# A change to a kernel

A Trainium2 kernel in raw Bass. Each change is traced through the code before it is run; then its result is given, and at the end why.

## The inputs

From the reference program:

~~~python
kernel_name = 'mk_prb_d1_jaxref_r8_b2efb3'
~~~

The reference program's inputs, by name, type and shape:

~~~text
L0_attn_x: float32 [8, 1024, 128]
L0_attn_ln_w: float32 [128]
L0_attn_ln_b: float32 [128]
L0_attn_W_in: float32 [772, 128]
L0_attn_conv_w: float32 [512, 4]
L0_attn_conv_b: float32 [512]
L0_attn_dt_bias: float32 [4]
L0_attn_A_log: float32 [4]
L0_attn_D: float32 [4]
L0_attn_rms_w: float32 [256]
L0_attn_W_out: float32 [128, 256]
L0_ffn_kernel_router_DE: float32 [128, 8]
L0_ffn_kernel_gating_EDF: float32 [8, 128, 256]
L0_ffn_kernel_up_EDF: float32 [8, 128, 256]
L0_ffn_kernel_down_EFD: float32 [8, 256, 128]
~~~

## The kernel

This version passes the check below. Parts that the changes do not touch are left out, as marked.

~~~python
from contextlib import ExitStack
import concourse.bass as bass
from concourse import mybir
F32 = mybir.dt.float32
F32R = mybir.dt.float32r
BF16 = mybir.dt.bfloat16
I32 = mybir.dt.int32
ALU = mybir.AluOpType
ACT = mybir.ActivationFunctionType
AX = mybir.AxisListType.X
P = 128
NB, SEQ, D = 8, 1024, 128
NT = NB * SEQ // P
NH, HD = 4, 64
DI = NH * HD
NS = 128
CONV = DI + 2 * NS
TAPS = 4
PADW = 4
SW = SEQ + PADW
GT = 512
GC = GT // P
NG = NB * SEQ // GT
SC = SEQ // P
NCT = CONV // P
NAT = NCT + DI // P
XT0, BT, CT, ZT0 = 0, 2, 3, 4
ORDER = (BT, CT, XT0, XT0 + 1, ZT0, ZT0 + 1)
HALO = TAPS - 1
E, F = 8, 256
K = 2
ROUTE = E + NH
PS = 2 * P
MP = K * NT * P // PS + E
ROW = D + 4
R = 4
TURN0, TURN1 = 2, MP // R
EPS = 1e-5
EXP_FLOOR = -104.0
MASKED = -1.0e30
def program(nc, x, ln_w, ln_b, w_in_t, w_dt, conv_w, conv_b, dt_bias, a_log, d_skip, rms_w, w_out_t,
            router, gate_w, up_w, down_w, out):
    ctx = ExitStack()
    with ctx:
        def sb(name, shape, dt=F32):
            return ctx.enter_context(nc.sbuf_tensor(name, shape, dt))
        def sem(name):
            return ctx.enter_context(nc.semaphore(name))
        bank = [ctx.enter_context(nc.psum_tensor(f"bank{i}", [P, 512], F32)) for i in range(8)]
        slots_d = nc.dram_tensor("slots_d", (MP * PS, ROW), F32, kind="Internal").ap()
        moe_d = nc.dram_tensor("moe_d", (K * NT * P, D), F32, kind="Internal").ap()
        cs_d = nc.dram_tensor("cs_d", (2, NT * NH * P), F32, kind="Internal").ap()
        ncs_d = nc.dram_tensor("ncs_d", (2 * NH, NT, P), F32, kind="Internal").ap()
# ... lines 54 to 91 left out
        l_sb = sb("l_sb", [P, 2, NH * P])
        m_sb = sb("m_sb", [P, 2, NH * P])
        xdt = sb("xdt", [P, 2, DI])
        xde = sb("xde", [P, 2, DI])
# ... lines 96 to 111 left out
        route_sb = raw[:, 2064:2064 + NT * ROUTE].rearrange("p (t c) -> p t c", c=ROUTE)
        xn2 = [m_sb[:, u, :] for u in range(2)]
        xt_g = [l_sb[:, u, :] for u in range(2)]
        te = [v.rearrange("p (t e) -> p t e", e=E) for v in
              [act[:, 3072 + i * 512:3072 + (i + 1) * 512] for i in range(6)]
              + [m_sb[:, 0, :], m_sb[:, 1, :], xde[:, :, :].rearrange("p a n -> p (a n)")]]
        th = [act[:, i * 256:(i + 1) * 256].rearrange("p (t h) -> p t h", h=NH) for i in range(6)]
        tv = [small[:, i * NT:(i + 1) * NT] for i in range(10)]
# ... lines 120 to 130 left out
        ddr0 = raw[:, 1440:1440 + 2 * NH * P // 2]
        ym = [raw[:, r * 2 * D:(r + 1) * 2 * D] for r in range(R)]
        ht = [raw[:, (2 * R + u * 4) * P:(2 * R + u * 4 + 4) * P] for u in range(2)]
        gu_raw = [raw[:, i * 1024:(i + 1) * 1024] for i in range(3)] + [act[:, 0:1024]]
        gu_hi, gu_lo = xw_hi[:, 0:E * 2 * F], xw_lo[:, 0:E * 2 * F]
# ... lines 136 to 162 left out
        (dd_done, l_done, front_done, b_done, m_done, xdt_done, xde_done, mid_done, yo_done, y_done, keep_done,
         state_done, yt_done, skip_done, gate_done, sq_done, o_done, o_kept, row_done, xn_done) = (sem(n) for n in (
            "dd_done", "l_done", "front_done", "b_done", "m_done", "xdt_done", "xde_done", "mid_done", "yo_done",
            "y_done", "keep_done", "state_done", "yt_done", "skip_done", "gate_done", "sq_done", "o_done", "o_kept",
            "row_done", "xn_done"))
        (xt_done, xts_done, gu_done, silu_m, h_done, ht_done, hts_done, id_done, out_done, ym_done) = (
            sem(n) for n in ("xt_done", "xts_done", "gu_done", "silu_m", "h_done", "ht_done", "hts_done", "id_done",
                             "out_done", "ym_done"))
        gu_hi_done, gu_lo_done, xhi_done = sem("gu_hi_done"), sem("gu_lo_done"), sem("xhi_done")
        ms_done, rms_sq, rms_done, resid_done, place_free, moe_sum, total_done = (sem(n) for n in (
            "ms_done", "rms_sq", "rms_done", "resid_done", "place_free", "moe_sum", "total_done"))
        def by_head(t):
            return t.rearrange("p (h c) -> p h c", h=NH)
        def tile_ix(nn):
            return bass.ds(nn, 1)
        def per_head(t, nn):
            return t[:, tile_ix(nn), :].rearrange("p a h -> p (a h)").unsqueeze(2).broadcast_to([P, NH, HD])
        block = ctx.enter_context(nc.Block())
        def over_sequences(eng, body):
            body(0)
            with eng.Fori(1, NB - 1) as b:
                body(b)
            body(NB - 1)
        def over_pairs(eng, stages, beside=()):
            def turn(m, checked):
                for r in range(R):
                    for fn, lag in stages:
                        if not checked or 0 <= m * R + r - lag < MP:
                            fn(m + (r - lag) // R, (r - lag) % R)
                    if not checked:
                        for fn in beside:
                            fn(m - TURN0, r)
            lags = [lag for _, lag in stages]
            assert (TURN1 - TURN0) * R == NT and 0 <= min(lags) and max(lags) <= R
            for m in range(TURN0):
                turn(m, True)
            with eng.Fori(TURN0, TURN1) as m:
                turn(m, False)
            for m in range(TURN1, -(-(MP + max(lags)) // R)):
                turn(m, True)
        def is_first(m):
            return isinstance(m, int) and m <= 0
        def is_last(b):
            return isinstance(b, int) and b == NB - 1
        def group_act(g):
            return act[:, (g % 2) * NAT * GT:(g % 2 + 1) * NAT * GT].rearrange("p (t n) -> p t n", n=GT)
        def in_group(j):
            return slice((j % GC) * P, (j % GC + 1) * P)
        @block.sync
        def _(sp):
# ... lines 213 to 235 left out
            def dd_loads(b):
                for i in range(SC // 2):
                    if not (is_first(b) and i < 2):
                        sp.wait_ge(dd_done, b * SC + 2 * i - 2)
                    n = b * SC + 2 * i
                    sp.dma_start(dd_l[0:8, i % 2, :, :].bitcast(F32), ncs_d[:, bass.ds(n, 2), :])\
                        .then_inc(ld_dd[i % 2], 16)
                    sp.dma_start(dd_r[8:10, i % 2, :].bitcast(F32), cs_d[:, bass.ds(n * NH * P, 2 * NH * P)])\
                        .then_inc(ld_dd[i % 2], 16)
            over_sequences(sp, dd_loads)
            def gate_up_load(dst, e, n, signal):
                for g, w in enumerate((gate_w, up_w)):
                    sp.dma_start(dst.rearrange("p (e g f) -> p e g f", e=n, g=2)[:, :, g, :],
                                 w[e:e + n].rearrange("e d f -> d e f")).then_inc(signal, 16)
# ... lines 250 to 258 left out
            def slot_load(m, r):
                if not is_first(m):
                    sp.wait_ge(id_done, (m - 1) * R + r + 1)
                sp.dma_start(rows[:, r, :, :], slots_d[bass.ds((m * R + r) * PS, PS), :]
                             .rearrange("(p c) v -> p c v", c=2)).then_inc(ld_slot[r], 16)
            def load_again(m, r):
                sp.wait_ge(place_free, m * R + r + 1)
                sp.dma_start(x_again[r], x[:, tile_ix(m * R + r), :].rearrange("p a d -> p (a d)"))\
                    .then_inc(ld_again[r], 16)
# ... lines 268 to 283 left out
        def _(pool):
            n = [0]
            def chain(ins):
                n[0] += 1
                ins.then_inc(pool_chain, 1)
                pool.wait_ge(pool_chain, n[0])
# ... lines 290 to 317 left out
            def inputs_to_end(nn, u):
                pool.wait_ge(xdt_done, nn + 1)
                nc.gpsimd.tensor_tensor(by_head(xde[:, u, :]), by_head(xdt[:, u, :]), per_head(e_end, nn),
                                        ALU.mult).then_inc(xde_done, 1)
            def prepare_rows(b, j):
                nn, r = b * SC + j, j % R
                if not (is_first(b) and j < R):
                    pool.wait_ge(slots_done, 1)
                    pool.wait_ge(scat[r], 16 * K * (b * 2 + j // R))
# ... lines 327 to 329 left out
                                      slot_i[:, tile_ix(nn), :].rearrange("p a k -> p (a k)")).then_inc(row_done, 1)
                pool.wait_ge(xn_done, nn + 1)
                pool.sem_inc(scatters, 1)
                nc.gpsimd.tensor_copy(rows[:, r, 1, 0:D], rows[:, r, 0, 0:D]).then_inc(row_done, 1)
                pool.wait_ge(row_done, 3 * (nn + 1))
                pool.sem_inc(scatters, 1)
            def scatter(r, c):
                nc.gpsimd.indirect_dma_start(
                    out=slots_d, out_offset=bass.IndirectOffsetOnAxis(ap=slot_st[:, r, c:c + 1], axis=0),
                    in_=rows[:, r, c, :], in_offset=None).then_inc(scat[r], 16)
            def sequence(b):
                for j in range(SC):
                    nn = b * SC + j
                    if j:
                        pool.wait_ge(state_done, nn)
                        nc.gpsimd.tensor_tensor(by_head(state_k[:, :]), by_head(state[:, :]),
                                                per_head(e_tot, nn), ALU.mult).then_inc(keep_done, 1)
                    prepare_rows(b, j)
                    scatter(j % R, 0)
                    if not (is_last(b) and j == SC - 1):
                        inputs_to_end(nn + 1, (j + 1) % 2)
                    scatter(j % R, 1)
            inputs_to_end(0, 0)
            over_sequences(pool, sequence)
            def moe_scatter(m, r):
                pool.wait_ge(id_done, m * R + r + 1)
                pool.wait_ge(ym_done, m * R + r + 1)
                pool.sem_inc(scatters, 1)
                for c in range(2):
                    nc.gpsimd.indirect_dma_start(
                        out=moe_d, out_offset=bass.IndirectOffsetOnAxis(ap=slot_st[:, r, c:c + 1], axis=0),
                        in_=ym[r][:, c * D:(c + 1) * D], in_offset=None,
                        bounds_check=K * NT * P - 1, oob_is_err=False).then_inc(st_moe[r], 16)
            over_pairs(pool, [(moe_scatter, 0)])
            for k in range(7):
                pool.wait_ge(ld_sum[k], 32)
                nc.gpsimd.tensor_tensor(y_ch[k % 4][0], y_ch[k % 4][0], y_ch[k % 4][1], ALU.add).then_inc(moe_sum, 1)
        @block.scalar
        def _(act_e):
            A = nc.scalar.activation
            n = [0]
            def chain(ins):
                n[0] += 1
                ins.then_inc(act_chain, 1)
                act_e.wait_ge(act_chain, n[0])
            act_e.wait_ge(var_done, 1)
            A(t_b, t_a, ACT.Sqrt).then_inc(sq_r1, 1)
            act_e.wait_ge(q_done, 1)
            A(sq2, q_in, ACT.Sqrt).then_inc(sq_q, 1)
            act_e.wait_ge(ld_w, 16 * 12)
            A(a_pos, alog_in, ACT.Exp).then_inc(a_exp, 1)
            act_e.wait_ge(w_ln_done, 1)
            A(w_hi[:, :], w_ln, ACT.Copy).then_inc(w_hi_done, 1)
            for i in range(2):
                A(wo_sb[:, i, :], wo_raw[:, i, :], ACT.Copy, scale=rms_c[:, i:i + 1]).then_inc(w_hi_done, 1)
            def group(it):
                for u in range(2):
                    g = it * 2 + u
                    act_e.wait_ge(a_tp, g + 1)
                    if not is_first(it):
                        act_e.wait_ge(a_rt, g - 1)
                        act_e.wait_ge(a_lo, g - 1)
                    A(xt_g[u], bank[u][:, :], ACT.Copy).then_inc(a_xt, 1)
                    act_e.wait_ge(sq_q, 1)
                    act_e.wait_ge(a_xt, g + 1)
                    A(xw_hi[:, bass.ds(it * SW + PADW + u * GT, GT)], xt_g[u], ACT.Copy).then_inc(a_hi, 1)
            group(0)
            with act_e.Fori(1, NB) as it:
                group(it)
            act_e.wait_ge(dabs, 1)
            A(th[2], th[1], ACT.Exp, scale=-1.0).then_inc(dexp, 1)
            act_e.wait_ge(cs_copied, 2)
            A(e_cs[:, :, :], cs_sb[:, :, :], ACT.Exp).then_inc(e_done, 1)
            A(e_tot[:, :, :], th[5], ACT.Exp).then_inc(e_done, 1)
            act_e.wait_ge(dsub_done, 1)
            A(e_end[:, :, :], th[3], ACT.Exp).then_inc(e_done, 1)
            def keep_proj(g6, i, par):
                act_e.wait_ge(proj_ps, g6 + i + 1)
                t = ORDER[i]
                A(proj[:, t, HALO:] if t < NCT else group_act(par)[:, t, :], bank[0][:, :], ACT.Identity,
                  bias=proj_b[:, t:t + 1]).then_inc(proj_done, 1)
            def tap0(g6, i, par):
                act_e.wait_ge(proj_done, g6 + i + 1)
                t = ORDER[i]
                A(group_act(par)[:, t, :], proj[:, t, HALO:], ACT.Identity, bias=cb_c[:, t:t + 1],
                  scale=taps[:, t, HALO:]).then_inc(tap0_done, 1)
            def halo(g, par):
                src = proj[:, :, GT:] if par else xw_hi[:, 0:HALO].bitcast(F32).unsqueeze(1).broadcast_to([P, NCT, HALO])
                A(proj[:, :, 0:HALO], src, ACT.Copy).then_inc(halo_done, 1)
                act_e.wait_ge(halo_done, g + 1)
            def silu(g, par):
                act_e.wait_ge(taps_done, (g + 1) * NCT * HALO)
                act_e.wait_ge(proj_done, (g + 1) * NAT)
                conv, gate = (act[:, (par * NAT + t) * GT:(par * NAT + t + n) * GT]
                              for t, n in ((0, NCT), (NCT, NAT - NCT)))
                A(conv, conv, ACT.Silu).then_inc(silu_done, 1)
                A(gate, gate, ACT.Silu).then_inc(gate_silu, 1)
            def decays(nn, u):
                act_e.wait_ge(dd_done, nn + 1)
                A(l_sb[:, u, :], bank[2][:, :], ACT.Exp).then_inc(l_done, 1)
            act_e.wait_ge(e_done, 3)
            halo(0, 0)
            for i in range(NAT):
                keep_proj(0, i, 0)
                if i < NCT:
                    tap0(0, i, 0)
            act_e.wait_ge(gap_done, 1)
            A(te[3], te[1], ACT.Exp).then_inc(gap_exp, 1)
            act_e.wait_ge(top2_done, 1)
            A(tv[4], tv[3], ACT.Exp).then_inc(top2_exp, 1)
            silu(0, 0)
            decays(0, 0)
            act_e.wait_ge(dp_done, 1)
            A(tv[7], tv[6], ACT.Exp).then_inc(dp_exp, 1)
            act_e.wait_ge(norm_done, 2)
            act_e.wait_ge(st_zero, 16 * 8)
            act_e.wait_ge(slots_done, 1)
            def row(nn, r, uses):
                act_e.wait_ge(norm_done, 2)
                if uses is not None:
                    act_e.wait_ge(scat[r], 16 * K * uses)
                t = tile_ix(nn)
                A(rows[:, r, 0, 0:D], x_sb[:, t, :].rearrange("p a d -> p (a d)"), ACT.Identity,
                  bias=nmr1[:, t], scale=r1[:, t]).then_inc(xn_done, 1)
            def keep_out(nn):
                act_e.wait_ge(norm_done, 2)
                act_e.wait_ge(o_done, nn + 1)
                act_e.wait_ge(xn_done, nn + 1)
                A(x_sb[:, tile_ix(nn), :].rearrange("p a d -> p (a d)"), bank[7][:, 0:D], ACT.Copy)
                A(ssq[:, tile_ix(nn)], bank[7][:, D:D + 1], ACT.Copy).then_inc(o_kept, 1)
            def square(nn, u):
                act_e.wait_ge(gate_done, nn + 1)
                A(sq[:, u, :], yg[:, u, :], ACT.Square).then_inc(sq_done, 1)
            def sequence(b):
                first, last = is_first(b), is_last(b)
                for j in range(SC):
                    nn, q, g = b * SC + j, j % GC, j // GC
                    more = not (last and g == 1)
                    nxt, g6 = b * 2 + g + 1, (b * 2 + g + 1) * NAT
                    if not (first and j < 4):
                        keep_out(nn - 4)
                    if not (last and j == SC - 1):
                        decays(nn + 1, (j + 1) % 2)
                    row(nn, j % R, None if first and j < R else b * 2 + j // R)
                    if more and q == 0:
                        halo(nxt, 1 - g)
                    if more and q < 3:
                        keep_proj(g6, 2 * q, 1 - g)
                    if more and q == 0:
                        tap0(g6, 0, 1 - g)
                    if more and q == 3:
                        silu(nxt, 1 - g)
                    if not (first and j < 2):
                        square(nn - 2, j % 2)
                    if more and q == 1:
                        tap0(g6, 2, 1 - g)
                    if more and q < 3:
                        keep_proj(g6, 2 * q + 1, 1 - g)
                    if more and q < 2:
                        tap0(g6, 2 * q + 1, 1 - g)
                    if last and g == 1 and q:
                        weights_high(q - 1)
            def weights_high(i):
                if i < 3:
                    act_e.wait_ge(ld_moe_w, 32)
                else:
                    act_e.wait_ge(ld_moe_w2, 48)
                A(gu_hi[:, i * 1024:(i + 1) * 1024], gu_raw[i], ACT.Copy).then_inc(gu_hi_done, 1)
            over_sequences(act_e, sequence)
            weights_high(3)
            keep_out(NT - 4)
            keep_out(NT - 3)
            for n_ in (NT - 2, NT - 1):
                square(n_, n_ % 2)
            for n_ in (NT - 2, NT - 1):
                keep_out(n_)
            act_e.wait_ge(ms_done, 1)
            A(t_b, t_a, ACT.Sqrt).then_inc(rms_sq, 1)
            def silu_pair(m, r):
                act_e.wait_ge(gu_done, m * R + r + 1)
                for c in range(2):
                    a = A(l_sb[:, r % 2, c * F:(c + 1) * F], bank[2 + 2 * (r % 2) + c][:, 0:F], ACT.Silu)
                a.then_inc(silu_m, 1)
            def hidden_keep(m, r):
                act_e.wait_ge(ht_done, m * R + r + 1)
                A(ht[r % 2], bank[6 + r % 2][:, :], ACT.Copy).then_inc(hts_done, 1)
            def y_keep(m, r):
                if isinstance(m, int) and m * R + r == MP - 1:
                    act_e.wait_ge(id_done, MP)
                act_e.wait_ge(out_done, m * R + r + 1)
                A(ym[r], bank[1][:, 0:2 * D], ACT.Copy).then_inc(ym_done, 1)
            def residual(m, r):
                act_e.wait_ge(rms_done, 1)
                act_e.wait_ge(ld_again[r], 16 * (m + 1))
                t = tile_ix(m * R + r)
                A(x_again[r], x_again[r], ACT.Identity, bias=nmr1[:, t], scale=r12[:, t]).then_inc(resid_done, 1)
            over_pairs(act_e, [(y_keep, 4), (silu_pair, 1), (hidden_keep, 2)], [residual])
        @block.tensor
        def _(pe):
            mm = nc.tensor.matmul
            def turn_x(it, u):
                g = it * 2 + u
                if not is_first(it):
                    pe.wait_ge(a_xt, g - 1)
                pe.wait_ge(a_xn, g * 4 + 4)
                for i in range(4):
                    tp = nc.tensor.transpose(bank[u][:, i * P:(i + 1) * P], xn2[u][:, i * P:(i + 1) * P], ident[:, :])
                tp.then_inc(a_tp, 1)
            def route(it, u):
                g = it * 2 + u
                pe.wait_ge(a_xt, g + 1)
                if not is_first(it):
                    pe.wait_ge(a_rs, g - 1)
                for i in range(4):
                    rt = mm(bank[4 + u][:, i * ROUTE:(i + 1) * ROUTE], xt_g[u][:, i * P:(i + 1) * P], rdt_w[:, :],
                            start=True, stop=True)
                rt.then_inc(a_rt, 1)
            pe.wait_ge(consts, 2)
            turn_x(0, 0)
            turn_x(0, 1)
            pe.wait_ge(lnb_done, 1)
            mm(bank[7][:, 0:NH], lnb_b[:, :], wdt_sb[:, :], start=True, stop=True)
            for t in range(NAT):
                c = slice(DI + t * P, DI + (t + 1) * P) if t < NCT else slice((t - NCT) * P, (t - NCT + 1) * P)
                m = mm(bank[7][:, NH + t:NH + t + 1], w_raw[:, c], lnb_c, start=True, stop=True)
            m.then_inc(dtb_ps, 1)
            pe.wait_ge(wdt_done, 1)
            route(0, 0)
            with pe.Fori(1, NB) as it:
                turn_x(it, 0)
                route(it - 1, 1)
                turn_x(it, 1)
                route(it, 0)
            route(NB - 1, 1)
            pe.wait_ge(adt_done, 1)
            adt = th[4].rearrange("p t h -> p (t h)")
            mm(bank[7][:, 0:256], upper[:, :], adt, start=True, stop=True)
            mm(bank[7][:, 256:512], ones[:, :], adt, start=True, stop=True).then_inc(cs_ps, 1)
            pe.wait_ge(cs_copied, 2)
            csf = cs_sb[:, :, :].rearrange("p t h -> p (t h)")
            nc.tensor.transpose(bank[6][:, 0:P], csf[:, 0:P], ident[:, :])
            nc.tensor.transpose(bank[6][:, P:2 * P], csf[:, P:2 * P], ident[:, :]).then_inc(csT_ps, 1)
            pe.wait_ge(wdve_done, 1)
            pe.wait_ge(w_hi_done, 3)
            for done in (a_hi, a_xt, a_rs):
                pe.wait_ge(done, NG)
            pe.wait_ge(a_lo, NG)
            def project(b, half, g6, i):
                if not (isinstance(g6, int) and g6 + i < 1):
                    pe.wait_ge(proj_done, g6 + i)
                t = ORDER[i]
                c = slice(DI + t * P, DI + (t + 1) * P) if t < NCT else slice((t - NCT) * P, (t - NCT + 1) * P)
                for a, (w, v) in enumerate(((w_hi, xw_hi), (w_hi, xw_lo), (w_lo, xw_hi))):
                    m = mm(bank[0][:, :], w[:, c], v[:, bass.ds(b * SW + PADW + half * GT, GT)], start=(a == 0),
                           stop=(a == 2))
                m.then_inc(proj_ps, 1)
            def exponents(b, j):
                nn, pr, o = b * SC + j, (j // 2) % 2, j % 2
                pe.wait_ge(ld_dd[pr], 32 * (b * 2 + j // 4 + 1))
                if not (is_first(b) and j < 1):
                    pe.wait_ge(l_done, nn)
                mm(bank[2][:, :], dd_l[:, pr, o, :], dd_r[:, pr, o * NH * P:(o + 1) * NH * P], start=True, stop=False)
                mm(bank[2][:, :], ident_b[:, :], mask_b[:, :].unsqueeze(1).broadcast_to([P, NH, P]),
                   start=False, stop=True).then_inc(dd_done, 1)
            def front(b, j):
                if j % GC == 0:
                    pe.wait_ge(silu_done, b * 2 + j // GC + 1)
                ab, cs, fb = group_act(j // GC), in_group(j), bank[3 + j % 2]
                mm(fb[:, 0:P], ab[:, BT, cs], ab[:, CT, cs], start=True, stop=True)
                for i, t in enumerate((XT0, XT0 + 1, BT)):
                    tp = nc.tensor.transpose(fb[:, (i + 1) * P:(i + 2) * P], ab[:, t, cs], ident[:, :])
                tp.then_inc(front_done, 1)
            def middle(b, j):
                nn, u = b * SC + j, j % 2
                if is_first(b) and j < 1:
                    pe.wait_ge(m_done, 1)
                else:
                    pe.wait_ge(y_done, nn)
                pe.wait_ge(xde_done, nn + 1)
                for h in range(NH):
                    mm(bank[5][:, h * HD:(h + 1) * HD], m_sb[:, u, h * P:(h + 1) * P],
                       xdt[:, u, h * HD:(h + 1) * HD], start=True, stop=True)
                if j:
                    mm(bank[5][:, DI:2 * DI], group_act(j // GC)[:, CT, in_group(j)], state[:, :], start=True, stop=True)
                mm(bank[6][:, 0:DI], b_sb[:, u, :], xde[:, u, :], start=True, stop=True).then_inc(mid_done, 1)
            def turn_y(nn, u, early):
                pe.wait_ge(y_done, nn + 1)
                if not early:
                    pe.wait_ge(skip_done, nn)
                for c in range(2):
                    tp = nc.tensor.transpose(bank[1][:, c * P:(c + 1) * P], y_sb[:, u, c * P:(c + 1) * P], ident[:, :])
                tp.then_inc(yt_done, 1)
            def project_out(nn, u, early):
                pe.wait_ge(sq_done, nn + 1)
                if not early:
                    pe.wait_ge(o_kept, nn)
                for c in range(2):
                    mm(bank[7][:, 0:D], yg[:, u, c * P:(c + 1) * P], wo_sb[:, c, :], start=(c == 0), stop=(c == 1))
                for c in range(2):
                    m = mm(bank[7][:, D:D + 1], sq[:, u, c * P:(c + 1) * P], ones[:, 0:1], start=(c == 0),
                           stop=(c == 1))
                m.then_inc(o_done, 1)
            pe.wait_ge(e_done, 2)
            pe.wait_ge(csp_done, 4)
            for i in range(NAT):
                project(0, 0, 0, i)
            pe.wait_ge(oh_done, 1)
            ohf = oh_b.rearrange("p t e -> p (t e)")
            mm(bank[4][:, :], strict_b[:, :], ohf, start=True, stop=True)
            mm(bank[5][:, :], ones_b[:, :], ohf, start=True, stop=True).then_inc(rank_ps, 1)
            exponents(0, 0)
            front(0, 0)
            pe.wait_ge(slots_done, 1)
            def sequence(b):
                first, last = is_first(b), is_last(b)
                for j in range(SC):
                    nn, q, g = b * SC + j, j % GC, j // GC
                    ahead = not (last and j == SC - 1)
                    more = not (last and g == 1) and q < 3
                    nxt = (b if g == 0 else b + 1), 1 - g, (b * 2 + g + 1) * NAT
                    if ahead:
                        exponents(b, j + 1)
                    if ahead and q < 3:
                        front(b, j + 1)
                    if more:
                        project(*nxt, 2 * q)
                    if not (first and j < 3):
                        project_out(nn - 3, (j - 3) % 2, first and j < 4)
                    middle(b, j)
                    if not (first and j < 1):
                        turn_y(nn - 1, (j - 1) % 2, first and j < 2)
                    if more:
                        project(*nxt, 2 * q + 1)
                    if ahead and q == 3:
                        front(b, j + 1)
            over_sequences(pe, sequence)
            project_out(NT - 3, (NT - 3) % 2, False)
            turn_y(NT - 1, (NT - 1) % 2, False)
            project_out(NT - 2, (NT - 2) % 2, False)
            project_out(NT - 1, (NT - 1) % 2, False)
            pe.wait_ge(o_kept, NT)
            pe.wait_ge(gu_lo_done, 1)
            pe.wait_ge(eid_done, 1)
            def expert(m, r):
                return pe.value_load(eid[0:1, bass.ds(m * R + r, 1)], min_val=0, max_val=E - 1)
            def gate_up(m, r):
                ex = expert(m, r)
                pe.wait_ge(xts_done, m * R + r + 1)
                for c in range(2):
                    for a, (xs, w) in enumerate(((x_hi, gu_hi), (x_hi, gu_lo), (x_lo, gu_hi))):
                        gu = mm(bank[2 + 2 * (r % 2) + c][:, :], xs[:, r % 2, c * P:(c + 1) * P],
                                w[:, bass.ds(ex * (2 * F), 2 * F)], start=(a == 0), stop=(a == 2))
                gu.then_inc(gu_done, 1)
            def turn_x(m, r):
                pe.wait_ge(ld_slot[r], 16 * (m + 1))
                for c in range(2):
                    tp = nc.tensor.transpose(bank[0][:, c * P:(c + 1) * P], rows[:, r, c, 0:D], ident[:, :])
                tp.then_inc(xt_done, 1)
            def turn_h(m, r):
                pe.wait_ge(h_done, m * R + r + 1)
                for i in range(4):
                    tp = nc.tensor.transpose(bank[6 + r % 2][:, i * P:(i + 1) * P], m_sb[:, r % 2, i * P:(i + 1) * P],
                                             ident[:, :])
                tp.then_inc(ht_done, 1)
            def down(m, r):
                ex = expert(m, r)
                pe.wait_ge(hts_done, m * R + r + 1)
                if not (is_first(m) and r < 1):
                    pe.wait_ge(ym_done, m * R + r)
                for c in range(2):
                    for f in range(2):
                        o = mm(bank[1][:, c * D:(c + 1) * D], ht[r % 2][:, (2 * c + f) * P:(2 * c + f + 1) * P],
                               dn_sb[:, bass.ds(ex * (2 * D) + f * D, D)], start=(f == 0), stop=(f == 1))
                o.then_inc(out_done, 1)
            over_pairs(pe, [(gate_up, 1), (turn_x, 0), (turn_h, 2), (down, 3)])
        @block.vector
        def _(dve):
            V = nc.vector
            n = [0]
            def chain(ins):
                n[0] += 1
                ins.then_inc(dve_chain, 1)
                dve.wait_ge(dve_chain, n[0])
            for t in (xw_hi, xw_lo):
                V.memset(t[:, :].rearrange("p (b s) -> p b s", b=NB)[:, :, 0:PADW].bitcast(F32), 0.0)
            V.memset(dd_l[:, :, :, :].bitcast(F32), 1.0)
            for t in range(NT):
                if t % 8 == 0:
                    dve.wait_ge(ld_x[t // 8], 16)
                st = V.bn_stats(stats[:, t, :], x_sb[:, t, :])
            chain(st)
            me, mo, ve, vo = (stats[:, :, i] for i in (1, 4, 2, 5))
            chain(V.tensor_tensor(mean, me, mo, ALU.add))
            chain(V.tensor_scalar(nm, mean, -0.5, None, ALU.mult))
            chain(V.tensor_tensor(t_a, me, mo, ALU.subtract))
            chain(V.tensor_tensor(t_a, t_a, t_a, ALU.mult))
            chain(V.tensor_tensor(var, ve, vo, ALU.add))
            chain(V.scalar_tensor_tensor(out=var, in0=t_a, scalar=float(D // 4), in1=var, op0=ALU.mult, op1=ALU.add))
            chain(V.tensor_scalar(var, var, 1.0 / D, None, ALU.mult))
            V.tensor_scalar(t_a, var, EPS, None, ALU.add).then_inc(var_done, 1)
            dve.wait_ge(sq_r1, 1)
            chain(V.reciprocal(r1, t_b))
            chain(V.tensor_tensor(t_b, r1, r1, ALU.mult))
            chain(V.tensor_tensor(t_b, t_b, var, ALU.mult))
            V.tensor_scalar(q_in, t_b, EPS, None, ALU.add).then_inc(q_done, 1)
            dve.wait_ge(sq_q, 1)
            chain(V.reciprocal(r12, sq2))
            V.tensor_tensor(nmr1, nm, r1, ALU.mult).then_inc(norm_done, 1)
            V.tensor_tensor(r12, r12, r1, ALU.mult).then_inc(norm_done, 1)
            dve.wait_ge(norm_done, 2)
            def norm_group(it, u):
                g = it * 2 + u
                if not is_first(it):
                    dve.wait_ge(a_tp, g - 1)
                for i in range(4):
                    t = bass.ds(it * 8 + u * 4 + i, 1)
                    V.tensor_scalar(xn2[u][:, i * P:(i + 1) * P], x_sb[:, t, :].rearrange("p a d -> p (a d)"),
                                    nm[:, t], r12[:, t], ALU.add, ALU.mult).then_inc(a_xn, 1)
            norm_group(0, 0)
            norm_group(0, 1)
            dve.wait_ge(ld_w, 16 * 12)
            chain(V.memset(lnb_b[:, :], 1.0))
            V.tensor_scalar(lnb_b[:, :], lnb_b[:, :], lnb_c, None, ALU.mult).then_inc(lnb_done, 1)
            V.tensor_scalar(rdt_w[:, E:ROUTE], wdt_sb[:, :], lnw_c, None, ALU.mult).then_inc(wdt_done, 1)
            V.tensor_scalar(w_ln, w_raw, lnw_c, None, ALU.mult).then_inc(w_ln_done, 1)
            dve.wait_ge(a_exp, 1)
            chain(V.tensor_scalar(a_neg, a_pos, -1.0, None, ALU.mult))
            dve.wait_ge(dtb_ps, 1)
            V.tensor_copy(proj_b[:, :], bank[7][:, NH:NH + NAT])
            chain(V.tensor_tensor(dtb, dtb_in, bank[7][:, 0:NH], ALU.add))
            dve.wait_ge(w_hi_done, 3)
            chain(V.tensor_tensor(w_lo[:, :], w_ln, w_hi[:, :].bitcast(F32), ALU.subtract))
            dve.wait_ge(consts, 2)
            for i in range(2):
                for a in range(2):
                    last = V.tensor_copy(dd_r[0:8, i, a * NH * P:(a + 1) * NH * P], ddr0[0:8, :])
            last.then_inc(wdve_done, 1)
            V.tensor_copy(rev, rev_i)
            V.tensor_copy(iota_f, iota_r)
            V.tensor_copy(meta[:, :, 0, 0], tokid)
            chain(V.tensor_copy(meta[:, :, 1, 0], tokid))
            chain(V.tensor_scalar(meta[:, :, 1, 0], meta[:, :, 1, 0], float(NT * P), None, ALU.add))
            def low_part(it, u):
                g = it * 2 + u
                dve.wait_ge(a_hi, g + 1)
                c = bass.ds(it * SW + PADW + u * GT, GT)
                V.tensor_tensor(xw_lo[:, c], xt_g[u], xw_hi[:, c].bitcast(F32), ALU.subtract).then_inc(a_lo, 1)
                dve.wait_ge(a_rt, g + 1)
                V.tensor_copy(route_sb[:, bass.ds(g * 4, 4), :],
                              bank[4 + u][:, 0:4 * ROUTE].rearrange("p (t c) -> p t c", c=ROUTE)).then_inc(a_rs, 1)
            with dve.Fori(1, NB) as it:
                for u in range(2):
                    norm_group(it, u)
                    low_part(it - 1, u)
            low_part(NB - 1, 0)
            low_part(NB - 1, 1)
            dve.wait_ge(a_rs, NG)
            def over_tok(c):
                return c.unsqueeze(1).broadcast_to([P, NT, NH])
            chain(V.tensor_tensor(th[0], route_sb[:, :, E:ROUTE], over_tok(dtb), ALU.add))
            V.scalar_tensor_tensor(out=th[1], in0=th[0], scalar=-1.0, in1=th[0], op0=ALU.mult, op1=ALU.max)\
                .then_inc(dabs, 1)
            dve.wait_ge(dexp, 1)
            chain(V.tensor_scalar(th[3], th[2], 2.0, None, ALU.add))
            chain(V.reciprocal(th[3], th[3]))
            chain(V.tensor_tensor(th[2], th[2], th[3], ALU.mult))
            chain(V.tensor_tensor(th[3], th[2], th[2], ALU.mult))
            chain(V.tensor_scalar(th[5], th[3], 1.0 / 17, None, ALU.mult))
            for c in (15, 13, 11, 9, 7, 5, 3):
                chain(V.scalar_tensor_tensor(out=th[5], in0=th[5], scalar=1.0 / c, in1=th[3], op0=ALU.add,
                                             op1=ALU.mult))
            chain(V.scalar_tensor_tensor(out=th[5], in0=th[5], scalar=1.0, in1=th[2], op0=ALU.add, op1=ALU.mult))
            chain(V.tensor_scalar(th[0], th[0], 0.0, None, ALU.max))
            chain(V.scalar_tensor_tensor(out=dts[:, :, :], in0=th[5], scalar=2.0, in1=th[0], op0=ALU.mult,
                                         op1=ALU.add))
            V.tensor_tensor(th[4], dts[:, :, :], over_tok(a_neg), ALU.mult).then_inc(adt_done, 1)
            dve.wait_ge(cs_ps, 1)
            V.tensor_copy(cs_sb[:, :, :], bank[7][:, 0:256].rearrange("p (t h) -> p t h", h=NH))\
                .then_inc(cs_copied, 1)
            V.tensor_copy(th[5], bank[7][:, 256:512].rearrange("p (t h) -> p t h", h=NH)).then_inc(cs_copied, 1)
            dve.wait_ge(cs_copied, 2)
            chain(V.tensor_tensor(th[3], th[5], cs_sb[:, :, :], ALU.subtract))
            V.tensor_scalar(th[3], th[3], 0.0, None, ALU.min).then_inc(dsub_done, 1)
            dve.wait_ge(csT_ps, 1)
            tp = bank[6][:, 0:2 * P].rearrange("p (k l) -> p k l", k=2)
            hi, lo, nhi, nlo = (csp[:, i, :, :] for i in range(4))
            V.tensor_copy(hi, tp).then_inc(csp_done, 1)
            dve.wait_ge(csp_done, 1)
            V.tensor_tensor(lo, tp, hi.bitcast(F32), ALU.subtract).then_inc(csp_done, 1)
            dve.wait_ge(csp_done, 2)
            V.tensor_scalar(nhi, hi.bitcast(F32), -1.0, None, ALU.mult).then_inc(csp_done, 1)
            V.tensor_scalar(nlo, lo.bitcast(F32), -1.0, None, ALU.mult).then_inc(csp_done, 1)
            def other_taps(g, par, lo, hi):
                for n_ in range(lo, hi):
                    i, k = divmod(n_, HALO)
                    t = ORDER[i]
                    if k:
                        dve.wait_ge(taps_done, g * NCT * HALO + n_)
                    else:
                        dve.wait_ge(tap0_done, g * NCT + i + 1)
                    V.scalar_tensor_tensor(out=group_act(par)[:, t, :], in0=proj[:, t, k:k + GT],
                                           scalar=taps[:, t, k:k + 1], in1=group_act(par)[:, t, :],
                                           op0=ALU.mult, op1=ALU.add).then_inc(taps_done, 1)
            def over_e(c):
                return c.unsqueeze(2).broadcast_to([P, NT, E])
            def over_t(c):
                return c.unsqueeze(1).broadcast_to([P, NT, E])
            lg, gap, pick, ex, oh0, gap2, oh1, pos, cnt = te
            chain(V.tensor_tensor(lg, route_sb[:, :, 0:E], over_e(sq2), ALU.mult))
            chain(V.tensor_reduce(tv[0], lg, AX, ALU.max))
            chain(V.tensor_tensor(gap, lg, over_e(tv[0]), ALU.subtract))
            V.tensor_scalar(gap, gap, EXP_FLOOR, None, ALU.max).then_inc(gap_done, 1)
            dve.wait_ge(gap_done, 1)
            chain(V.scalar_tensor_tensor(out=pick, in0=gap, scalar=0.0, in1=over_t(rev), op0=ALU.is_ge,
                                         op1=ALU.mult))
            chain(V.tensor_reduce(tv[1], pick, AX, ALU.max))
            chain(V.tensor_tensor(oh0, pick, over_e(tv[1]), ALU.is_equal))
            chain(V.scalar_tensor_tensor(out=gap2, in0=oh0, scalar=-1.0e4, in1=gap, op0=ALU.mult, op1=ALU.add))
            V.tensor_reduce(tv[3], gap2, AX, ALU.max).then_inc(top2_done, 1)
            dve.wait_ge(top2_done, 1)
            chain(V.tensor_tensor(pick, gap2, over_e(tv[3]), ALU.is_equal))
            chain(V.tensor_tensor(pick, pick, over_t(rev), ALU.mult))
            chain(V.tensor_reduce(tv[1], pick, AX, ALU.max))
            chain(V.tensor_tensor(oh1, pick, over_e(tv[1]), ALU.is_equal))
            V.tensor_tensor(oh_b, oh0, oh1, ALU.add).then_inc(oh_done, 1)
            other_taps(0, 0, 0, NCT * HALO)
            dve.wait_ge(gap_exp, 1)
            chain(V.tensor_reduce(tv[0], ex, AX, ALU.add))
            chain(V.reciprocal(tv[5], tv[0]))
            dve.wait_ge(top2_exp, 1)
            chain(V.tensor_tensor(tv[6], tv[4], tv[5], ALU.mult))
            V.tensor_tensor(tv[6], tv[6], tv[5], ALU.subtract).then_inc(dp_done, 1)
            dve.wait_ge(rank_ps, 1)
            chain(V.tensor_copy(cnt, bank[5][:, :].rearrange("p (t e) -> p t e", e=E)))
            src, spare = cnt, [lg, gap2]
            step, turn = 1, 0
            while step < NT:
                dst = spare[turn % 2]
                V.tensor_copy(dst[:, 0:step, :], src[:, 0:step, :])
                chain(V.tensor_tensor(dst[:, step:, :], src[:, step:, :], src[:, 0:NT - step, :], ALU.add))
                src, step, turn = dst, 2 * step, turn + 1
            incl = src
            chain(V.tensor_tensor(pos, incl, bank[4][:, :].rearrange("p (t e) -> p t e", e=E), ALU.add))
            chain(V.tensor_tensor(pos, pos, cnt, ALU.subtract))
            chain(V.tensor_scalar(cnt_i, incl[:, NT - 1, :], float(PS - 1), None, ALU.add))
            chain(V.tensor_scalar(cnt_i, cnt_i, PS.bit_length() - 1, None, ALU.arith_shift_right))
            chain(V.tensor_copy(ntl, cnt_i))
            chain(V.memset(base, 0.0))
            for e in range(1, E):
                chain(V.tensor_tensor(base[:, e:e + 1], base[:, e - 1:e], ntl[:, e - 1:e], ALU.add))
            chain(V.tensor_scalar(base_s, base, float(PS), None, ALU.mult))
            chain(V.tensor_tensor(pos, pos, over_t(base_s), ALU.add))
            for c, oh in enumerate((oh0, oh1)):
                chain(V.tensor_tensor(pick, oh, pos, ALU.mult))
                chain(V.tensor_reduce(tv[8], pick, AX, ALU.add))
                chain(V.tensor_copy(slot_i[:, :, c], tv[8]))
            dve.wait_ge(dp_exp, 1)
# ... lines 887 to 891 left out
            def by_token(b, j, fill):
                nn, u = b * SC + j, j % 2
                fb = bank[3 + u]
                dve.wait_ge(front_done, nn + 1)
                V.tensor_tensor(by_head(xdt[:, u, :]), by_head(fb[:, P:P + DI]), per_head(dts, nn),
                                ALU.mult).then_inc(xdt_done, 1)
                V.tensor_copy(b_sb[:, u, :], fb[:, 3 * P:4 * P]).then_inc(b_done, 1)
                fill()
                dve.wait_ge(l_done, nn + 1)
                V.tensor_tensor(m_sb[:, u, :].rearrange("p (h l) -> p h l", h=NH),
                                l_sb[:, u, :].rearrange("p (h l) -> p h l", h=NH),
                                fb[:, 0:P].unsqueeze(1).broadcast_to([P, NH, P]), ALU.mult).then_inc(m_done, 1)
            def outputs(b, j):
                nn, u, later = b * SC + j, j % 2, b * (SC - 1) + j
                dve.wait_ge(mid_done, nn + 1)
                if j:
                    if not (is_first(b) and j == 1):
                        dve.wait_ge(y_done, nn)
                    V.tensor_tensor(by_head(yo_sb[:, :]), by_head(bank[5][:, DI:2 * DI]), per_head(e_cs, nn),
# ... lines 911 to 918 left out
            def pair_experts():
                chain(V.memset(eid_f[0:1, :], 0.0))
                for e in range(1, E):
                    chain(V.scalar_tensor_tensor(out=eid_f[0:1, :], in0=iota_f[0:1, :], scalar=base[0:1, e:e + 1],
                                                 in1=eid_f[0:1, :], op0=ALU.is_ge, op1=ALU.add))
                V.tensor_copy(eid[:, :], eid_f[0:1, :]).then_inc(eid_done, 1)
            def skip(nn, j):
                ab, cs = group_act(j // GC), in_group(j)
                dve.wait_ge(yt_done, nn + 1)
                if not (isinstance(nn, int) and nn < 1):
                    dve.wait_ge(gate_done, nn)
                for c in range(2):
                    sk = V.scalar_tensor_tensor(out=yd_sb[:, c * P:(c + 1) * P], in0=ab[:, XT0 + c, cs],
                                                scalar=ds_c[:, c:c + 1], in1=bank[1][:, c * P:(c + 1) * P],
                                                op0=ALU.mult, op1=ALU.add)
                sk.then_inc(skip_done, 1)
            def gate(nn, j, group):
                ab, cs, u = group_act(j // GC), in_group(j), j % 2
                dve.wait_ge(skip_done, nn + 1)
                if j % GC == 0:
                    dve.wait_ge(gate_silu, group + 1)
                V.tensor_tensor(yg[:, u, :].rearrange("p (c l) -> p c l", c=2),
                                yd_sb[:, :].rearrange("p (c l) -> p c l", c=2), ab[:, ZT0:ZT0 + 2, cs],
                                ALU.mult).then_inc(gate_done, 1)
            FILL = (((0, 0), (0, 0), (0, 1), (1, 4)),
# ... lines 944 to 947 left out
            def sequence(b):
                first, last = is_first(b), is_last(b)
                for j in range(SC):
                    nn, q, g = b * SC + j, j % GC, j // GC
                    def fill(place):
                        if not (last and g == 1):
                            other_taps(b * 2 + g + 1, 1 - g, *FILL[q][place])
# ... lines 955 to 971 left out
            def weights_low(i):
                dve.wait_ge(gu_hi_done, i + 1)
                c = slice(i * 1024, (i + 1) * 1024)
                w = V.tensor_tensor(gu_lo[:, c], gu_raw[i], gu_hi[:, c].bitcast(F32), ALU.subtract)
                if i == 3:
                    w.then_inc(gu_lo_done, 1)
# ... lines 978 to 990 left out
            def x_keep(m, r):
                dve.wait_ge(xt_done, m * R + r + 1)
                V.tensor_copy(x_hi[:, r % 2, :], bank[0][:, 0:PS]).then_inc(xhi_done, 1)
                dve.wait_ge(xhi_done, m * R + r + 1)
                V.tensor_tensor(x_lo[:, r % 2, :], bank[0][:, 0:PS], x_hi[:, r % 2, :].bitcast(F32), ALU.subtract)\
                    .then_inc(xts_done, 1)
            def destination(m, r):
                if not is_first(m):
                    dve.wait_ge(st_moe[r], 16 * 2 * m)
                V.tensor_copy(slot_st[:, r, :], rows[:, r, :, D]).then_inc(id_done, 1)
            def hidden(m, r):
                dve.wait_ge(silu_m, m * R + r + 1)
                for c in range(2):
                    h = V.scalar_tensor_tensor(out=m_sb[:, r % 2, c * F:(c + 1) * F],
                                               in0=l_sb[:, r % 2, c * F:(c + 1) * F],
                                               scalar=rows[:, r, c, D + 1:D + 2],
                                               in1=bank[2 + 2 * (r % 2) + c][:, F:2 * F], op0=ALU.mult, op1=ALU.mult)
                h.then_inc(h_done, 1)
            def residual(m, r):
                dve.wait_ge(resid_done, m * R + r + 1)
                t = tile_ix(m * R + r)
                xt = x_sb[:, t, :].rearrange("p a d -> p (a d)")
                V.scalar_tensor_tensor(out=xt, in0=xt, scalar=var[:, t], in1=x_again[r], op0=ALU.mult, op1=ALU.add)\
                    .then_inc(place_free, 1)
# ... lines 1015 to 1024 left out
def kernel(**inputs):
# ... lines 1026 to 1051 left out
    for name, v in arrays.items():
        v = np.ascontiguousarray(v)
        feeds[f"in_{name}"] = v
        args.append(nc.dram_tensor(f"in_{name}", v.shape, mybir.dt.from_np(v.dtype), kind="ExternalInput").ap())
    args.append(nc.dram_tensor("out_0", (P, NT, D), F32, kind="ExternalOutput").ap())
# ... lines 1057 to 1061 left out
~~~

## The check

Each version is built for the chip and then run in the instruction-level simulator with its race detector on. The run must end, and the outputs must be finite and agree with the reference within bounds. A version can fail by a data race, a semaphore race, a deadlock, NaN or inf, wrong values, a read of memory that it has not written, or a refusal by the build. The simulator fills memory that was never written with NaN and refuses most reads of bytes that still belong to an earlier tile.

## Change 1, to the kernel above

~~~diff
--- before.py
+++ after.py
@@ -517,7 +517,7 @@
                 if isinstance(m, int) and m * R + r == MP - 1:
                     act_e.wait_ge(id_done, MP)
                 act_e.wait_ge(out_done, m * R + r + 1)
-                A(ym[r], bank[1][:, 0:2 * D], ACT.Copy).then_inc(ym_done, 1)
+                A(ym[r], bank[1][:, r % 2 * 2 * D:(r % 2 + 1) * 2 * D], ACT.Copy).then_inc(ym_done, 1)
             def residual(m, r):
                 act_e.wait_ge(rms_done, 1)
                 act_e.wait_ge(ld_again[r], 16 * (m + 1))
@@ -694,11 +694,11 @@
             def down(m, r):
                 ex = expert(m, r)
                 pe.wait_ge(hts_done, m * R + r + 1)
-                if not (is_first(m) and r < 1):
-                    pe.wait_ge(ym_done, m * R + r)
+                if not (is_first(m) and r < 2):
+                    pe.wait_ge(ym_done, m * R + r - 1)
                 for c in range(2):
                     for f in range(2):
-                        o = mm(bank[1][:, c * D:(c + 1) * D], ht[r % 2][:, (2 * c + f) * P:(2 * c + f + 1) * P],
+                        o = mm(bank[1][:, (r % 2 * 2 + c) * D:(r % 2 * 2 + c + 1) * D], ht[r % 2][:, (2 * c + f) * P:(2 * c + f + 1) * P],
                                dn_sb[:, bass.ds(ex * (2 * D) + f * D, D)], start=(f == 0), stop=(f == 1))
                 o.then_inc(out_done, 1)
             over_pairs(pe, [(gate_up, 1), (turn_x, 0), (turn_h, 2), (down, 3)])
~~~

### Trace

1. The hunks.
- Hunk 1, ScalarE `y_keep`: the copy into `ym[r]` reads `bank[1]` columns `r % 2 * 256` to `+256` instead of 0:256. It still waits on `out_done` and increments `ym_done`.
- Hunk 2a, TensorE `down`: the wait drops from `ym_done >= m*R + r` to `ym_done >= m*R + r - 1` and is skipped for the first two pairs instead of one.
- Hunk 2b, `down`: the matmul output moves to `bank[1]` columns `(r % 2 * 2 + c) * D`. `out_done` is untouched.

2. Constants. D = 128, R = 4, NT = 64, PS = 256, MP = 2·64·128/256 + 8 = 72. With p = m·R + r, the parity r % 2 equals p % 2 because R is even. `bank[1]` is [128, 512] fp32, exactly one 2 KiB bank per partition.

3. Bounds and addresses. Even p writes columns 0:128 and 128:256, odd p writes 256:384 and 384:512. `y_keep` reads 0:256 for even p and 256:512 for odd p, into `ym[r]` of width 2·D = 256. Writer and reader agree for each pair, all inside 512. `r` reaches both functions as the Python integer `(r - lag) % R`, so the slices are static. ScalarE reading fp32 PSUM and a 128-column matmul output are legal.

4. First read of the new half. In the `over_pairs` phase, columns 256:512 are first read by `y_keep` for p = 1, behind `act_e.wait_ge(out_done, m * R + r + 1)` = 2. The second `o.then_inc(out_done, 1)` sits on the last matmul of `down(1)`. The Trainium skill's TensorE page ("TensorE: Matmul & The Clock Gate") states that matmuls complete in program order, so all four outputs have landed by then.

5. Could the new wait be unmeetable? `ym_done` gains 1 per `y_keep`. p = 0 and 1 skip the wait. p = 2 needs 1, p = 40 needs 39, p = 71 needs 70, of 72 in all. `is_first(m)` holds for the integer m = 0 only; inside `Fori` (turns 2 to 17) the wait is always emitted. A lower threshold on a counter with one incrementing engine adds no cycle.

6. Same-byte reuse. `down(p)` overwrites the half last used by pair p − 2. `ym_done >= p - 1` means `y_keep(0..p-2)` have completed, so that half has been read. For p = 2: `ym_done >= 1`, `y_keep(0)` done. This hazard is closed by address.

7. Is `down(p)` ordered against `y_keep(p-1)`, which reads the other half of the same bank? The old wait `ym_done >= p` did this. What remains is `pe.wait_ge(hts_done, p + 1)`, incremented by `hidden_keep(p)`. At step s = m·R + r of `over_pairs`, ScalarE issues `y_keep(s-4)`, `silu_pair(s-1)`, `hidden_keep(s-2)`. So `hidden_keep(p)` is at step p + 2, and `y_keep(p-1)` is at step p + 3, later in the stream. `hts_done` cannot cover it.

8. Other TensorE waits before `down(p)`. At step s = p + 3 TensorE issues `gate_up(p+2)`, `turn_x(p+3)`, `turn_h(p+1)`, `down(p)`.
- `turn_h(p+1)` waits `h_done >= p + 2`, from `hidden(p+1)`, which waits `silu_m >= p + 2`, from `silu_pair(p+1)` at ScalarE step p + 2. That precedes `y_keep(p-1)`.
- `gate_up` waits on `xts_done` from VectorE's `x_keep`, and `turn_x` on `ld_slot`, whose load waits `id_done`. `destination` waits `st_moe[r]` for the pair four earlier, a `moe_scatter` behind that older pair's `ym_done`. For `turn_x(p+3)` the load needs `destination(p-1)`, hence `y_keep(p-5)` at most.
- VectorE's stage list for this phase is in the lines left out (1015 to 1024); no printed wait ties TensorE to `y_keep(p-1)`.

9. Trips by hand. p = 1: after `out_done` = 1, ScalarE at step 4 may read columns 0:256. TensorE at step 4 runs `down(1)` with only `hts_done >= 2` (ScalarE step 3) and writes 256:512. No semaphore lies between them in either direction. p = 40: `down(40)` writes 0:256 after `ym_done >= 39` while `y_keep(39)` reads 256:512. p = 71: `down(71)` against `y_keep(70)`, whose extra `id_done` wait does not apply (only p = 71). Both accesses cover all 128 partitions, so every quadrant is shared.

10. The rule. The Trainium skill, "PSUM — Partial Sum Buffer", states that a TensorE write and a ScalarE read in one bank and quadrant collide even at disjoint columns, raising an error and corrupting reads, and that guarding goes by bank, not address. The pair in step 9 is such a collision with nothing ordering it.

11. Accumulation bits. Each `start=(f == 0)` clears the whole bank's written-bits but not data. Groups run c = 0 then c = 1, each finished before the next starts, so sums stay right and the other half's data survives.

12. `ym[r]` reuse and `moe_scatter`'s `ym_done >= p + 1` keep their counts. `y_keep(p)` still follows `out_done >= p + 1`; the earlier `turn_y` use of `bank[1]` precedes through `pe.wait_ge(o_kept, NT)`.

13. Weighing. Addresses, counts and values hold, and no deadlock arises. The unordered pair `down(p)` against `y_keep(p-1)` on `bank[1]` exists on every schedule from p = 1 onward. The forecast is a data race reported as a PSUM bank conflict, with a residual chance that the detector compares bytes only.

Verdict before the run: it fails with a data race (chance of passing: 10 in 100).

### Result

The version failed with a data race.

~~~text
PsumBankConflict: PSUM bank conflict (core 0): PE WRITE(bank1) and the earlier Activation READ(bank1) both use PSUM bank 1, partitions 0-31, and nothing orders them: the earlier instruction is Activation instruction #587 and engine PE is only synchronized with Activation instructions through #586.
Prior Instruction I-2014 : ACT Activation wait:S[out_done]>=1 out=[dt.float32@raw_set:[[3072, 128], [1, 256]]] in=[dt.float32@bank1_set:[[512, 128], [1, 256]], 0, 1, 0] func=ActivationFunctionType.Copy  update:S[ym_done]++1
Current Instruction I-3313 :  PE Matmult out=[dt.float32@bank1_set+256:[[512, 128], [1, 128]]] in=[dt.float32@act_set:R[PE_tmp_3311][[6144, 128], [1, 128]], dt.float32@raw_set+1536:[[3072, 128], [1, 128]]] start_tensor_calc=True stop_tensor_calc=False tile_size=(128, 128) tile_position=(0, 0) 
~~~

## Why change 1 failed

Another version passed the same check. Against the failing version:

~~~diff
--- before.py
+++ after.py
@@ -512,12 +512,12 @@
                 a.then_inc(silu_m, 1)
             def hidden_keep(m, r):
                 act_e.wait_ge(ht_done, m * R + r + 1)
-                A(ht[r % 2], bank[6 + r % 2][:, :], ACT.Copy).then_inc(hts_done, 1)
+                A(ht[r % 2], bank[6][:, :], ACT.Copy).then_inc(hts_done, 1)
             def y_keep(m, r):
                 if isinstance(m, int) and m * R + r == MP - 1:
                     act_e.wait_ge(id_done, MP)
                 act_e.wait_ge(out_done, m * R + r + 1)
-                A(ym[r], bank[1][:, r % 2 * 2 * D:(r % 2 + 1) * 2 * D], ACT.Copy).then_inc(ym_done, 1)
+                A(ym[r], bank[1 + 6 * (r % 2)][:, 0:2 * D], ACT.Copy).then_inc(ym_done, 1)
             def residual(m, r):
                 act_e.wait_ge(rms_done, 1)
                 act_e.wait_ge(ld_again[r], 16 * (m + 1))
@@ -687,8 +687,10 @@
                 tp.then_inc(xt_done, 1)
             def turn_h(m, r):
                 pe.wait_ge(h_done, m * R + r + 1)
+                if not (is_first(m) and r < 1):
+                    pe.wait_ge(hts_done, m * R + r)
                 for i in range(4):
-                    tp = nc.tensor.transpose(bank[6 + r % 2][:, i * P:(i + 1) * P], m_sb[:, r % 2, i * P:(i + 1) * P],
+                    tp = nc.tensor.transpose(bank[6][:, i * P:(i + 1) * P], m_sb[:, r % 2, i * P:(i + 1) * P],
                                              ident[:, :])
                 tp.then_inc(ht_done, 1)
             def down(m, r):
@@ -698,7 +700,7 @@
                     pe.wait_ge(ym_done, m * R + r - 1)
                 for c in range(2):
                     for f in range(2):
-                        o = mm(bank[1][:, (r % 2 * 2 + c) * D:(r % 2 * 2 + c + 1) * D], ht[r % 2][:, (2 * c + f) * P:(2 * c + f + 1) * P],
+                        o = mm(bank[1 + 6 * (r % 2)][:, c * D:(c + 1) * D], ht[r % 2][:, (2 * c + f) * P:(2 * c + f + 1) * P],
                                dn_sb[:, bass.ds(ex * (2 * D) + f * D, D)], start=(f == 0), stop=(f == 1))
                 o.then_inc(out_done, 1)
             over_pairs(pe, [(gate_up, 1), (turn_x, 0), (turn_h, 2), (down, 3)])
~~~

The message pairs the ScalarE copy I-2014, which is `y_keep` for pair 0 (`out_done>=1`, `bank[1]` columns 0:256), with matmul I-3313 writing `bank1_set+256`, the first matmul of `down` for pair 1. With `r < 2` skipping the wait, `down(1)` waits only `hts_done >= 2`. That increment comes from `hidden_keep(1)`, the last ScalarE instruction of step 3, and `y_keep(0)` is the first of step 4, which fits #586 and #587. In the passing kernel `pe.wait_ge(ym_done, m * R + r)` ordered the two.

The deciding rule is stated in the Trainium skill, "PSUM — Partial Sum Buffer", and the message agrees: two engines may not use one bank and quadrant at once, even at disjoint columns. That page reports an error status and wrong reads on trn2, so a run on the chip could end in error with wrong values whenever the two overlap in time.

The repair gives `down` and `y_keep` `bank[1 + 6 * (r % 2)]`, so neighbouring pairs use banks 1 and 7 and `ym_done >= m * R + r - 1` covers the bank's previous reader. Bank 7 is freed by moving `turn_h` and `hidden_keep` to `bank[6]`, guarded by the new `pe.wait_ge(hts_done, m * R + r)`. The reported pair, `down(1)` against `y_keep(0)`, stays unordered but no longer shares a bank, and the waits order each bank's own reuse; the fault is cured, not hidden from the check.

The trace in hindsight. Step 7 decided it, and step 9 named the reported pair: `down(1)` writing 256:512 against `y_keep(0)` reading 0:256. Step 9's "No semaphore lies between them" is settled by the message for pair 1, and so is step 13's doubt whether the detector compares bytes only: it compares banks. Step 8's "`y_keep(p-5)` at most" follows only the load's `st_moe` path and is no bound on what TensorE is ordered behind: `hidden_keep(p)`, whose increment `down(p)` waits for, stands after `y_keep(p-2)` in ScalarE's step p + 2. That still falls short of `y_keep(p-1)`. Step 8 could not see VectorE's left-out stage list, and the conflicts claimed at p = 40 and p = 71 are not run.

To carry over. When a PSUM buffer is doubled and the writer's wait is loosened by one turn, check that the two copies lie in different banks; two column halves of one bank over the same partitions still need the wait on the previous turn's reader.
